# Transformer block: windowed attention, then ternary-weight feed-forward with low-rank term

A Trainium2 kernel in raw Bass, and a series of changes to it. Each change is traced through the code, then its result is given.

The kernel walks 32 steps of 256 rows, and each engine runs its own queue through iterations -2 to 34 of 32 slots. `due` places the work of a step at a slot of some iteration. `prologue` places one-time work, such as preparing the feed-forward weights in eight pieces, on a slot count that starts at 0 in iteration -2. Steps 0 and 1 keep their natural rows in `x_first` and are normalized and turned on chip; later steps load `xa` first with natural rows for the statistics and then with the transposed input. Engines and DMAs are ordered only by semaphore counts, so a version must keep each count unambiguous and must not put a wait ahead of the work in its own queue that leads to it.

## The inputs

The reference program's inputs, by name, type and shape:

~~~text
L0_attn_x: float32 [8, 1024, 512]
L0_attn_Wq: float32 [512, 512]
L0_attn_bq: float32 [512]
L0_attn_Wk: float32 [512, 512]
L0_attn_bk: float32 [512]
L0_attn_Wv: float32 [512, 512]
L0_attn_bv: float32 [512]
L0_attn_Wo: float32 [512, 512]
L0_attn_bo: float32 [512]
L0_ffn_fast_b: float32 [16, 16]
L0_ffn_w_fc: float32 [2048, 512]
L0_ffn_w_proj: float32 [512, 2048]
L0_ffn_u: float32 [2048, 16]
L0_ffn_v: float32 [16, 512]
L0_ffn_gate: float32 []
~~~

## The kernel

This version passes the check below. Parts that the changes do not touch are left out, as marked.

~~~python
from contextlib import ExitStack
import concourse.bass as bass
from concourse import mybir
P = 128
BATCH, SEQ, D = 8, 1024, 512
HEADS, HD = 16, 32
HIDDEN, RANK = 2048, 16
WINDOW = 256
STEP = 256
TILES = STEP // P
PER_SEQ = SEQ // STEP
NSTEP = BATCH * PER_SEQ
KD = D // P
KH = HIDDEN // P
GROUP = P // HD
NGROUP = HEADS // GROUP
SLOTS = NGROUP * TILES * GROUP
NKC = WINDOW // P + 1
WIN = NKC * P
RING = 2 * STEP
ST = 3 * HD
HALF = GROUP * TILES // 2
KAPPA = 2.0 ** 15
QK_BITS = 11
LR = 6 * RANK
EXP_LN_SET = "natural_log_exp_and_others"
EPS = 1e-5
XS = 2.0 ** 11
NEG = -1e38
F32, F16, BF16, U32 = mybir.dt.float32, mybir.dt.float16, mybir.dt.bfloat16, mybir.dt.uint32
ALU, ACT, AX = mybir.AluOpType, mybir.ActivationFunctionType, mybir.AxisListType
NAT_SLOT, XT_SLOT = {22: 0}, {39: 0}
A_STATS, STAT_OUT, STAT_IN = {36: 0, 38: 1}, {41: 0}, {44: 0}
A_NORM, A_SPLIT = {46: 0, 48: 1}, {50: 0, 52: 1}
QK_SLOT = {25: (0, 0), 29: (0, 1), 31: (1, 0), 33: (1, 1), 39: (2, 0), 41: (2, 1), 47: (3, 0), 49: (3, 1)}
V_SLOT = {35: (0, 0), 37: (0, 1), 43: (1, 0), 45: (1, 1)}
STACK_SLOT = {21: 0, 29: 1, 37: 2, 44: 3}
XR_SLOT = {19: 0, 20: 1}
WO_SLOT = {18: (0, 0), 19: (0, 1), 21: (1, 0), 23: (1, 1)}
Y_NORM, B_STATS, B_NORM = {23: 0, 27: 1}, {26: 0, 30: 1}, {28: 0, 32: 1}
Z_SLOT = {40: 0}
FF1_SLOT = {44 + 2 * m: m for m in range(8)}
FF2_PIECES = 4
FF2_SLOT = {59: (0, 0), 60: (0, 1), 62: (0, 2), 64: (0, 3), 66: (1, 0), 68: (1, 1), 70: (1, 2), 74: (1, 3)}
PIECES = 8
QK_EARLY = ({25: (0, 0), 26: (0, 1), 27: (1, 0), 28: (1, 1), 29: (2, 0), 30: (2, 1), 64: (3, 0), 65: (3, 1)},
            {39: (0, 0), 40: (0, 1), 41: (1, 0), 42: (1, 1), 43: (2, 0), 44: (2, 1), 45: (3, 0), 46: (3, 1)})
V_EARLY = ({66: (0, 0), 67: (0, 1), 68: (1, 0), 69: (1, 1)}, {47: (0, 0), 48: (0, 1), 49: (1, 0), 50: (1, 1)})
FIRST_STACK = {35: 0, 37: 1, 39: 2, 75: 3}
SECOND_X, VALUE_SCALE, WO_SCALE = 24, 25, 62
PIECE_SLOT = {58: 0, 64: 1, 69: 2, 76: 3, 81: 4, 88: 5, 94: 6, 100: 7}
PIECE_LOAD = {78: 4, 85: 5, 90: 6, 97: 7}
CONST_SLOT = {86: 0, 89: 1, 91: 2, 92: 3, 93: 4, 94: 5, 113: 6, 115: 7}
BEGIN, DRAIN = -2, 3
LAG_EXP, LAG_PARTS, LAG_SHIFT, LAG_PLACE = 1, 2, 4, 5
LAG_T, LAG_TEXP, LAG_MASK, LAG_PV, LAG_OT_HI, LAG_OT_LO = 12, 13, 14, 16, 17, 18
def need(eng, sem, value):
    if isinstance(value, int) and value <= 0:
        return
    eng.wait_ge(sem, value)
def settled_wait(eng, consts, sem, value):
    if not isinstance(value, int):
        value = eng.to_reg(value)
    eng.wait_ge(consts, 1)
    eng.wait_ge(sem, value)
class Iteration:
    def __init__(self, t, p):
        self.t, self.p = t, p
    def has(self, k):
        return not isinstance(self.t, int) or 0 <= self.t + k < NSTEP
    def step(self, k):
        return self.t + k, (self.p + k) % PER_SEQ
def run_iterations(eng, body):
    for t in range(BEGIN, NSTEP + DRAIN):
        body(Iteration(t, t % PER_SEQ))
def due(it, table, slot, lag, base, early=None, late=0):
    for back in range(3):
        if it.has(base - back):
            t, p = it.step(base - back)
            at = slot - lag + back * SLOTS
            entry = early[t].get(at - late) if early and t < 2 else table.get(at)
            if entry is not None:
                yield t, p, entry
def prologue(it, table, slot, lag):
    entry = table.get((it.t - BEGIN) * SLOTS + slot - lag)
    if entry is not None:
        yield entry
def lagged(it, slot, lag):
    j = slot - lag
    back = 0 if j >= 0 else 1
    return (it.has(-back), *it.step(-back), j + back * SLOTS)
def block_of(j):
    return j // (TILES * GROUP), j // GROUP % TILES, j % GROUP
# ... lines 94 to 98 left out
def tiles_before(t, p):
    return t * 28 - (0, 12, 8, 4)[p]
def tiles_through(t, p, hg):
    if isinstance(t, int) and t < 0:
        return 0
    return tiles_before(t, p) + tile_of(p, 2 * GROUP * hg + 2 * GROUP - 1)[3] + 1
def group_of(tile):
    seq, n = divmod(tile, 112)
    p, n = (0, 2 * n) if n < 16 else (1 + (n - 16) // 32, (n - 16) % 32)
    return (seq * PER_SEQ + p) * NGROUP + n // (2 * GROUP)
def key_chunks(p, qc):
    c = p * TILES + qc
    return [(i, c - NKC + 1 + i) for i in range(NKC) if c - NKC + 1 + i >= 0]
def steps(nc, A, W, out):
    with ExitStack() as ctx:
        def sb(name, shape, dt):
            return ctx.enter_context(nc.sbuf_tensor(name, shape, dt))
        def bank(name):
            return ctx.enter_context(nc.psum_tensor(name, [P, 512], F32))
        def sem(name):
            return ctx.enter_context(nc.semaphore(name))
# ... lines 120 to 128 left out
        V = sb("V", [P, SEQ // P, D], F32)
        NSM, NPT = 3, 12
# ... lines 131 to 139 left out
        PT = sb("PT", [P, NPT, 3, P], F32)
        OT = sb("OT", [P, 2, NGROUP, STEP], F16)
# ... lines 142 to 153 left out
        rows_hop = nc.dram_tensor("rows_hop", (2, STEP, 2), F32, kind="Internal").ap()
        x2_hop = nc.dram_tensor("x2_hop", (2, TILES, P, D), F32, kind="Internal").ap()
        qk_hop = nc.dram_tensor("qk_hop", (NGROUP, P, 4 * STEP), F16, kind="Internal").ap()
# ... lines 157 to 192 left out
        x_raw = xa[:].rearrange("p i d -> p (i d)").rearrange("p (k n) -> p k n", k=KD)
        x_first = V[:, 4:8].rearrange("p (t i) d -> p t i d", t=2)
        x_bank = (Tb, Ob)
        def natural_of(t):
            return x_first[:, t] if t < 2 else xa
        def split_source(t, i):
            return x_bank[i][:, :].rearrange("p (k n) -> p k n", k=KD) if t < 2 else x_raw[:, :, i * P:(i + 1) * P]
        def turned_of(t):
            return OT if t == 1 else xT
        names = """w_in0 w_in1 w_in2 w_in3 small0 small1 pool_ready key_rows w_hi w_lo w_scale col_max turned_max
            max_read qk_consts attn_consts f_in0 f_in1 f_in2 f_in3 f_in4 f_in5 f_in6 f_in7 f_sums f_mask f_block f_back neg_ready
            dve_step fac_done pool_step fb6_done vp_full pow_in_done pow_done s2_ready s2_full s2_done u_ready u_block u_back
            xn_in0 xn_in1 xn_in2 xt_in a_nat x_block a_st a_mv a_ve a_rs stat_out stat_in a_sub a_xn a_xh a_xl
            A_full Q_free V_free qk_hi_done qk_lo_done qk_out0 qk_out1 qk_out2 qk_out3 stacked0 stacked1 stacked2 stacked3
            S_full S_done S_exp lse_done isum_done shift_cd shift_a shift_b parts_hi parts_done shift_turned shift_done
            T_full T_exp T_masked PV_done OT_hi OT_lo
            xr_in0 xr_in1 y_st y_mv y_ve y_rs y_n x1_done b_st b_mv b_ve b_rs b_xn b_turned x2_out0 x2_out1 x2_in0 x2_in1 b_xh b_xl
            C_full C_free z_hi z_r1 z_mid z_done F_full0 F_full1 F_free0 F_free1 r2_hi r2_sq r2_lo
            c_st c_mv c_ve c_rs c_n c_out stored0 stored1""".split()
        M = {n: sem(n) for n in names}
        column_bank = (Fb[0], Fb[0], Fb[0], Ob, Cb)
        def x2_blocks(part, i):
            return x2T[:, part, :, i * P:(i + 1) * P].rearrange("p k (a j) -> p k a j", a=GROUP)
        def landed(i):
            return r32[:, i].rearrange("p (a k j) -> p k a j", a=GROUP, k=KD)
        def w_part(w, a):
            return W["w"][:, w, :, a].rearrange("p c k n -> p c (k n)")
        NA = 6
        NC = 3
        NF = 5
        def qk_pos(t, hg):
            return hg if t < 2 else (0, 1, 3, 5)[hg]
        def v_pos(t, i):
            return 4 + i if t < 2 else (2, 4)[i]
        def a_bank(t, pos):
            return Cb if t < 2 and pos % 2 else Ab
# ... lines 229 to 239 left out
                pe.wait_ge(M["V_free"], t * TILES)
            elif t or pos > 1:
                need(pe, *a_freed(t, pos - (2 if t < 2 else 1)))
        def xrow(ap, t, i):
            if isinstance(t, int):
                r0 = t * STEP + i * P
                return ap[r0:r0 + P, :]
            return ap[bass.ds(t * STEP + i * P, P), :]
        block = ctx.enter_context(nc.Block())
        @block.sync
        def _(sp):
            def load_natural(t):
                if t > 2:
                    sp.wait_ge(M["a_xl"], t * TILES)
                rows = A["x"][t * STEP:(t + 1) * STEP, :].rearrange("(i p) d -> p i d", p=P)
                sp.dma_start(natural_of(t)[:], rows).then_inc(M[f"xn_in{min(t, 2)}"], 16)
            def load_turned(t):
                sp.wait_ge(M["a_mv"], (t + 1) * TILES)
                sp.dma_start(x_raw.rearrange("p k n -> p (k n)"), A["xt"][t]).then_inc(M["xt_in"], 16)
            def rows_out(t):
                sp.wait_ge(M["a_rs"], t + 1)
                need(sp, M["stat_in"], (t - 3) * 16)
                sp.dma_start(rows_hop[t % 2].rearrange("(i p) c -> p i c", p=P), amv[:, t % 2]).then_inc(M["stat_out"], 16)
            def rows_in(t):
                sp.wait_ge(M["stat_out"], (t - 1) * 16)
                need(sp, M["a_xn"], (t - 2) * TILES)
                src = rows_hop[t % 2].rearrange("(o s) c -> o (s c)", o=1).to_broadcast([P, 2 * STEP])
                sp.dma_start(xrows[:].rearrange("p s c -> p (s c)"), src).then_inc(M["stat_in"], 16)
            def x2_out(t, i):
                sp.wait_ge(M["b_turned"], t * TILES + i + 1)
# ... lines 270 to 274 left out
            def x2_in(t, i):
                sp.wait_ge(M[f"x2_out{i}"], (t + 1) * GROUP * 16)
                need(sp, M["r2_lo"], t * (KH // 2) - 1 + i if t else 0)
                sp.dma_start(r32[:, i], x2_hop[t % 2, i]).then_inc(M[f"x2_in{i}"], 16)
            def weights():
                def load_weight(w):
                    sp.dma_start(w_raw[w], A[("Wq", "Wk", "Wv", "Wo")[w]]).then_inc(M[f"w_in{w}"], 16)
                load_natural(0)
                load_weight(0)
                for k, name in enumerate(("bq", "bk")):
                    sp.dma_start(bqk[:, k, :], A[name]).then_inc(M["small0"], 16)
                load_weight(1)
                load_natural(1)
                load_weight(2)
                sp.dma_start(W["bv"][:], A["bv"].rearrange("(a d) -> a d", a=1).to_broadcast([P, D])).then_inc(M["small1"], 16)
                sp.dma_start(W["bo"][:], A["bo"].rearrange("(a d) -> a d", a=1).to_broadcast([P, D])).then_inc(M["small1"], 16)
                sp.dma_start(u_in, A["u"].rearrange("(m p) r -> p m r", p=P)).then_inc(M["small1"], 16)
                sp.dma_start(v_in, A["v"]).then_inc(M["small1"], 16)
                sp.dma_start(fbT, A["fast_b"]).then_inc(M["small1"], 16)
                sp.dma_start(gate, A["gate"].rearrange("(a b) -> a b", a=1).to_broadcast([P, 1])).then_inc(M["small1"], 16)
                load_weight(3)
                load_natural(2)
            def place_shift(t, p, hg):
                n = t * NGROUP + hg
                if n == 0:
                    sp.wait_ge(M["key_rows"], 3)
                sp.wait_ge(M["shift_turned"], n + 1)
                need(sp, M["T_full"], tiles_through(t - 1, (p - 1) % PER_SEQ, hg))
                rows = turned[ST:ST + 2 * GROUP].rearrange("p (o a) n -> p o (a n)", o=1)
                sp.dma_start(QK3[ST:ST + 2 * GROUP, hg * GROUP:(hg + 1) * GROUP, 0, :],
                             rows.to_broadcast([2 * GROUP, GROUP, STEP])).then_inc(M["shift_done"], 16)
            def stage(t, hg):
                sp.wait_ge(M["qk_hi_done"], t * NGROUP + hg + 1)
                sp.wait_ge(M["qk_lo_done"], t * NGROUP + hg + 1)
                need(sp, M[f"stacked{hg}"], t * 6 * 16)
                sp.dma_start(qk_hop[hg], qkp[:, hg % 2].rearrange("p w a n -> p (w a n)")).then_inc(M[f"qk_out{hg}"], 16)
            def stack(t, p, hg):
                ring = 1 + p % (RING // STEP)
                sp.wait_ge(M[f"qk_out{hg}"], (t + 1) * 16)
                need(sp, M["T_full"], tiles_through(t - 1, (p - 1) % PER_SEQ, hg))
                pieces = qk_hop[hg].rearrange("(r i) (j n) -> i r j n", r=GROUP, n=STEP)
                for term, parts_of in enumerate(((0, 2), (0, 3), (1, 2))):
                    for block, j in zip((0, ring), parts_of):
                        sp.dma_start(QK3[term * HD:(term + 1) * HD, hg * GROUP:(hg + 1) * GROUP, block, :],
                                     pieces[:, :, j]).then_inc(M[f"stacked{hg}"], 16)
            def body(it):
                for s in range(SLOTS):
# ... lines 322 to 326 left out
                            rows_in(t)
                    for t, p, _ in due(it, STAT_OUT, s, 0, 3):
                        if t > 1:
                            rows_out(t)
                    for t, p, i in due(it, B_NORM, s, 3, -1):
                        x2_in(t, i)
                    for t, p, i in due(it, B_NORM, s, 1, -1):
                        x2_out(t, i)
                    for t, p, _ in due(it, XT_SLOT, s, 0, 3):
                        if t > 1:
                            load_turned(t)
                    for t, p, _ in due(it, NAT_SLOT, s, 0, 3):
                        if t > 2:
                            load_natural(t)
                    for hg in prologue(it, FIRST_STACK, s, 0):
                        stack(0, 0, hg)
                    for t, p, (hg, w) in due(it, QK_SLOT, s, 4, 2, QK_EARLY, 3):
                        if w == 1:
                            stage(t, hg)
                    for t, p, hg in due(it, STACK_SLOT, s, 0, 1):
                        if t > 0:
                            stack(t, p, hg)
                    for t, p, (i, piece) in due(it, FF2_SLOT, s, 6, -1):
                        if piece == FF2_PIECES - 1:
                            sp.wait_ge(M["c_out"], t * TILES + i + 1)
# ... lines 352 to 362 left out
        def _(pe):
            def turn_columns(k, cols):
                pe.wait_ge(M["col_max"], k + 1)
                need(pe, M["max_read"], k)
                if k == 3:
                    pe.wait_ge(M["a_xl"], 2 * TILES)
                for j, c in enumerate(cols):
                    mm = pe.transpose(column_bank[k][:, j * P:(j + 1) * P], c.to_broadcast([P, P]), idf)
                mm.then_inc(M["turned_max"], 1)
            def turn_x(t, i):
                pe.wait_ge(M["a_nat"], t * TILES + i + 1)
                need(pe, M["a_xl"], t * TILES)
                for k in range(KD):
                    mm = pe.transpose(x_bank[i][:, k * P:(k + 1) * P], x_first[:, t, i, k * P:(k + 1) * P], idf)
                mm.then_inc(M["x_block"], 1)
            def weights():
                pe.wait_ge(M["pool_ready"], 2)
# ... lines 380 to 382 left out
                turn_columns(1, [red[:, c:c + 1] for c in range(1, 4)])
            def turn_piece(n, q):
                g = 4 * n + q
                pe.wait_ge(M["f_mask"], g + 1)
                if g == 0:
                    pe.wait_ge(M["pool_ready"], 3)
                    pe.wait_ge(M["neg_ready"], 1)
                    pe.wait_ge(M["max_read"], 3)
                need(pe, M["f_back"], g - 1)
                for j in range(KD):
                    for w, sign in enumerate((idh, idn)):
                        mm = pe.matmul(Fb[g % 2][:, j * P:(j + 1) * P], f_masks[g % 4][:, w, j * P:(j + 1) * P], sign,
                                       start=(w == 0), stop=(w == 1), skip_group_check=True)
                mm.then_inc(M["f_block"], 1)
            def turn_factors(h):
                pe.wait_ge(M["u_ready"], 1)
                if h == 0:
                    pe.wait_ge(M["pool_ready"], 4)
                    pe.wait_ge(M["max_read"], 5)
                else:
                    pe.wait_ge(M["u_back"], 1)
                for j in range(8):
                    mm = pe.transpose(Cb[:, :].bitcast(BF16)[:, j * P:(j + 1) * P], u_stack[:, 8 * h + j], idb)
                mm.then_inc(M["u_block"], 1)
# ... lines 407 to 419 left out
            def scores(t, p, j):
                hg, qc, r = block_of(j)
                h = hg * GROUP + r
                if qc == 0 and r == 0:
                    pe.wait_ge(M[f"stacked{hg}"], (t + 1) * 6 * 16)
                need(pe, M["S_done"], t * SLOTS + j - 1)
                kc = key_chunks(p, qc)
                runs = []
                for place, c in kc:
                    if runs and (c % (RING // P)) == runs[-1][1] + runs[-1][2]:
                        runs[-1][2] += 1
                    else:
                        runs.append([place, c % (RING // P), 1])
                for place, slot, n in runs:
                    mm = pe.matmul(Sb[j % 2][:, place * P:(place + n) * P], Q3[0:ST, h, qc * P:(qc + 1) * P],
                                   K3[0:ST, h, slot * P:(slot + n) * P], start=True, stop=True,
                                   skip_group_check=True)
                mm.then_inc(M["S_full"], 1)
# ... lines 438 to 451 left out
            def weighted_values(t, p, hg):
                last = tile_of(p, 8 * hg + 2 * GROUP - 1)[3]
                pe.wait_ge(M["T_masked"], tiles_before(t, p) + last + 1)
                need(pe, M["OT_lo"], t * NGROUP + hg)
                pe.wait_ge(M["V_free"], (t + 1) * TILES)
                now, past = p * TILES, (p - 1) * TILES
                spans = [(now, 0, 0, STEP, 0), (now + 1, 2, P, P, 0)]
                if p:
                    spans = [(past + 1, 1, 0, STEP, GROUP), (past, 0, 0, P, GROUP)] + spans
                for k, (c, blk, q0, width, back) in enumerate(spans):
                    for r in range(GROUP):
                        h = hg * GROUP + r
                        n = tiles_before(t, p) + last - back - GROUP + 1 + r
                        src = PT[:, n % NPT].rearrange("p b n -> p (b n)")
                        mm = pe.matmul(Ob[r * HD:(r + 1) * HD, q0:q0 + width], V[:, c, h * HD:(h + 1) * HD],
                                       src[:, blk * P:blk * P + width], start=(k == 0),
                                       stop=(k == len(spans) - 1), skip_group_check=True)
                mm.then_inc(M["PV_done"], 1)
# ... lines 470 to 477 left out
            def values(t, i, half):
                if half == 0:
                    if t == 0:
                        pe.wait_ge(M["w_lo"], 3)
                    a_wait(pe, t, v_pos(t, i))
                    pe.wait_ge(M["a_xl"], t * TILES + i + 1)
                cols = slice(half * D // 2, (half + 1) * D // 2)
                mm = product3(a_bank(t, v_pos(t, i))[:, cols].rearrange("p (c n) -> p c n", c=2),
# ... lines 486 to 489 left out
            def queries_keys(t, hg, w):
                if t == 0 and hg == 0:
                    pe.wait_ge(M["w_lo"], w + 1)
                if w == 0:
                    a_wait(pe, t, qk_pos(t, hg))
                    pe.wait_ge(M["a_xl"], (t + 1) * TILES)
                mm = product3(a_bank(t, qk_pos(t, hg))[:, w * STEP:(w + 1) * STEP],
                              lambda a, k: W["w"][:, w, hg, a, k, :],
# ... lines 498 to 563 left out
            def body(it):
                for s in range(SLOTS):
                    for k in prologue(it, CONST_SLOT, s, -1):
                        if k == 0:
                            low_rank_weights()
                    for k in prologue(it, CONST_SLOT, s, 1):
                        if k == 0:
                            turn_columns(4, [red[:, 8:9], vss[:, 0:1]])
                        if k == 6:
                            output_scales()
                    for k in prologue(it, {WO_SCALE: 3}, s, 4):
                        turn_columns(k, [red[:, c:c + 1] for c in range(6, 8)])
                    for k in prologue(it, {VALUE_SCALE: 2}, s, 2):
                        turn_columns(k, [red[:, 4:5]])
                    for t in prologue(it, {SECOND_X: 1}, s, 4):
                        for i in range(TILES):
                            turn_x(t, i)
                    for h in range(2):
                        for k in prologue(it, CONST_SLOT, s, 4 + 2 * h):
                            if k == 5:
                                turn_factors(h)
                    if it.has(0):
                        scores(it.t, it.p, s)
                    for q in range(4):
                        for n in prologue(it, PIECE_SLOT, s, 7 + q):
                            turn_piece(n, q)
                    ok, t, p, i = lagged(it, s, LAG_PV)
                    if ok and i % 8 == 7:
                        weighted_values(t, p, i // 8)
                    for t, p, m in due(it, FF1_SLOT, s, 1, -1):
                        hidden_low_rank(t, m)
                    for t, p, (i, half) in due(it, V_SLOT, s, 0, 2, V_EARLY):
                        values(t, i, half)
                    for t, p, (hg, w) in due(it, QK_SLOT, s, 0, 2, QK_EARLY):
                        queries_keys(t, hg, w)
                    for t, p, (i, half) in due(it, WO_SLOT, s, 0, -1):
                        out_projection(t, i, half)
                    for t, p, _ in due(it, Z_SLOT, s, 0, -1):
# ... lines 602 to 612 left out
        def _(act):
            c_score, c_q, c_k = (act.alloc_register(n) for n in ("c_score", "c_q", "c_k"))
            def weight_hi(w):
                act.wait_ge(M["w_scale"], w + 1)
                act.activation(w_part(w, 0), w_raw[w].rearrange("p (c i) -> p c i", c=KD), ACT.Identity,
                               scale=sW[:, w:w + 1]).then_inc(M["w_hi"], 1)
# ... lines 619 to 629 left out
            def load_piece(n):
                if n > 3:
                    act.wait_ge(M["f_mask"], 4 * n - 4)
                src = (A["w_fc"].rearrange("(m p) i -> p m i", p=P)[:, 4 * n:4 * n + 4, :] if n < 4 else
                       A["w_proj"].rearrange("(c p) (m i) -> p c m i", p=P, m=4)[:, n - 4])
                act.dma_start(f_raw[n].rearrange("p (m i) -> p m i", m=4), src).then_inc(M[f"f_in{n}"], 16)
            def take_piece(n, q):
                g = 4 * n + q
                act.wait_ge(M["f_block"], g + 1)
                if n < 4:
                    dst, src = W["t1"][:, g].rearrange("p k n -> p (k n)"), Fb[g % 2][:, :]
                else:
                    dst, src = W["t2"][:, 4 * q:4 * q + 4, (n - 4) * P:(n - 3) * P], Fb[g % 2][:, :].rearrange("p (m n) -> p m n", m=4)
                act.activation(dst, src, ACT.Copy).then_inc(M["f_back"], 1)
# ... lines 644 to 686 left out
            def a_hi(t, i):
                if t < 2:
                    act.wait_ge(M["x_block"], t * TILES + i + 1)
                else:
                    act.wait_ge(M["a_xn"], (t - 2) * TILES + i + 1)
                    act.wait_ge(M["A_full"], t * NA if t > 2 else NA)
                cols = slice(i * P, (i + 1) * P)
                act.activation(turned_of(t)[:, 0, :, cols], split_source(t, i), ACT.Copy).then_inc(M["a_xh"], 1)
            def qk_bias(t, hg):
                act.wait_ge(M["A_full"], t * NA + qk_pos(t, hg) + 1)
# ... lines 697 to 708 left out
            def z_first(t):
                act.wait_ge(M["C_full"], (t + 1) * NC)
                act.activation(z_h[:], Cb[0:LR, 0:STEP], ACT.Copy).then_inc(M["z_hi"], 1)
            def z_second(t):
                act.wait_ge(M["z_r1"], t + 1)
                act.activation(z_m[:], z_r[:], ACT.Copy).then_inc(M["z_mid"], 1)
# ... lines 715 to 728 left out
            def body(it):
                for s in range(SLOTS):
# ... lines 731 to 741 left out
                        square_hi(t, m)
                    for t, p, i in due(it, A_SPLIT, s, 0, 3):
                        if t > 1:
                            a_hi(t, i)
                    for t in prologue(it, {SECOND_X: 1}, s, 5):
                        for i in range(TILES):
                            a_hi(t, i)
                    for w in prologue(it, {VALUE_SCALE: 2}, s, 4):
                        weight_hi(w)
                    for n in prologue(it, PIECE_LOAD, s, 0):
                        load_piece(n)
                    for q in range(4):
                        for n in prologue(it, PIECE_SLOT, s, 8 + q):
                            take_piece(n, q)
                    for h in range(2):
                        for k in prologue(it, CONST_SLOT, s, 5 + 2 * h):
                            if k == 5:
                                take_factors(h)
                    for w in prologue(it, {WO_SCALE: 3}, s, 9):
                        weight_hi(w)
                    for q in range(4):
                        for n in prologue(it, PIECE_SLOT, s, q):
                            piece_sums(n, q)
                    for t, p, i in due(it, B_NORM, s, 6, -1):
                        b_hi(t, i)
# ... lines 767 to 779 left out
        def _(v):
# ... lines 781 to 785 left out
            def leading_power(c0, c1):
                then(v.tensor_scalar(p2[:, c0:c1].bitcast(U32), bnd[:, c0:c1].bitcast(U32), 0x7F800000, None,
                                     ALU.bitwise_and))
            def inverse_powers(c0, c1, least=1e-20):
                then(v.tensor_scalar(bnd[:, c0:c1], bnd[:, c0:c1], least, None, ALU.max))
                leading_power(c0, c1)
                then(v.reciprocal(inv[:, c0:c1], p2[:, c0:c1]))
            def read_columns(k, dst, j0, j1, op):
                v.wait_ge(M["turned_max"], k + 1)
                return v.tensor_reduce(dst, column_bank[k][:, j0 * P:j1 * P].rearrange("p (j n) -> p j n", n=P), AX.X, op)
            def weight_max(w, col):
                v.wait_ge(M[f"w_in{w}"], 16)
                return v.tensor_reduce(red[:, col:col + 1], w_raw[w], AX.X, ALU.max, apply_absolute_value=True)
            def weight_scale(w, col):
                then(v.tensor_scalar(bnd[:, w:w + 1], redA[:, col:col + 1], 2.0 ** -14, 1e-24, ALU.mult, ALU.max))
                leading_power(w, w + 1)
                v.reciprocal(sW[:, w:w + 1], p2[:, w:w + 1]).then_inc(M["w_scale"], 1)
# ... lines 803 to 820 left out
            def value_consts():
                c = W["c"]
                v.wait_ge(M["small1"], 6 * 16)
                then(v.tensor_reduce(redA[:, 5:6], W["bv"][:], AX.X, ALU.max, apply_absolute_value=True))
                then(v.scalar_tensor_tensor(bnd[:, 6:7], redA[:, 4:5], 1.01 * D, redA[:, 5:6], ALU.mult, ALU.add))
                inverse_powers(6, 7)
                v.scalar_tensor_tensor(c[:, 2:3], inv[:, 6:7], 2.0 ** 14 / XS, p2[:, 2:3], ALU.mult, ALU.mult)
                then(v.tensor_scalar(W["bv"][:], W["bv"][:], inv[:, 6:7], 2.0 ** 14, ALU.mult, ALU.mult))
            def value_max():
                weight_max(2, 4).then_inc(M["col_max"], 1)
            def value_scale():
                read_columns(2, redA[:, 4:5], 0, 1, ALU.max).then_inc(M["max_read"], 1)
                v.wait_ge(M["max_read"], 3)
                weight_scale(2, 4)
# ... lines 835 to 841 left out
            def output_scale():
                read_columns(3, redA[:, 6:8], 0, 2, ALU.max).then_inc(M["max_read"], 1)
                v.wait_ge(M["max_read"], 4)
                weight_scale(3, 6)
                then(v.scalar_tensor_tensor(W["c"][:, 4:5], p2[:, 6:7], 2.0 ** -14, p2[:, 3:4], ALU.mult, ALU.mult))
            def weights():
# ... lines 848 to 850 left out
                for i in range(TILES):
                    a_rows(0, i)
                read_columns(0, redA[:, 0:1], 0, 1, ALU.max).then_inc(M["max_read"], 1)
                v.wait_ge(M["max_read"], 1)
                weight_scale(0, 0)
# ... lines 856 to 858 left out
                for i in range(TILES):
                    a_lo(0, i)
                read_columns(1, redA[:, 1:4], 0, 3, ALU.max).then_inc(M["max_read"], 1)
                v.wait_ge(M["max_read"], 2)
                weight_scale(1, 1)
# ... lines 864 to 868 left out
            def thresholds(n):
                s, h, w, c0 = (s1, h1, 4, 4 * n) if n < 4 else (s2, h2, 1, n - 4)
                v.wait_ge(M["f_sums"], n + 1)
                if n >= 4:
                    then(v.tensor_reduce(s2[:, c0:c0 + 1], s2p[:, 4 * c0:4 * c0 + 4], AX.X, ALU.add))
                then(v.tensor_scalar(s[:, c0:c0 + w], s[:, c0:c0 + w], w / (4.0 * D), EPS, ALU.mult, ALU.max))
                v.tensor_scalar(h[:, 0, c0:c0 + w], s[:, c0:c0 + w], -0.5, None, ALU.mult)
                then(v.tensor_scalar(h[:, 1, c0:c0 + w], s[:, c0:c0 + w], 0.5, None, ALU.mult))
# ... lines 877 to 883 left out
            def ffn_consts(k):
                c = W["c"]
                if k == 0:
                    then(v.tensor_reduce(red[:, 8:9], s1, AX.X, ALU.max))
                    v.wait_ge(M["vp_full"], 1)
                    then(v.tensor_copy(vp.rearrange("p k c -> p (k c)"), Cb[:, 0:KD * LR]))
                    then(v.tensor_tensor(vsq, vp[:, :, 0:RANK], vp[:, :, 0:RANK], ALU.mult))
                    v.tensor_reduce(vss[:, 0:1], vsq, AX.XY, ALU.add).then_inc(M["col_max"], 1)
                if k == 1:
                    read_columns(4, redA[:, 8:9], 0, 1, ALU.max)
                    read_columns(4, vss[:, 1:2], 1, 2, ALU.add).then_inc(M["max_read"], 1)
                    v.wait_ge(M["max_read"], 5)
                    v.tensor_tensor(pow_in[:, 0:1], redA[:, 7:8], vss[:, 1:2], ALU.mult)
                    v.scalar_tensor_tensor(g23[:, 0:1], gate, -1.0, gate, ALU.mult, ALU.max)
                    v.tensor_copy(pow_in[:, 1:2], vss[:, 1:2]).then_inc(M["pow_in_done"], 1)
                if k == 2:
# ... lines 900 to 921 left out
            def masked_scores(t, p, j):
# ... lines 923 to 928 left out
                v.tensor_tensor_reduce(Sm[:, j % NSM, c0:WIN], Sb[j % 2][:, c0:WIN], W["mask"][:, c0:WIN],
                                       W["c"][:, 3:4], 3e38, ALU.add, ALU.min,
                                       nmax[:, hg % 2, j % 8:j % 8 + 1]).then_inc(M["S_done"], 1)
            def turn_shift(t, hg):
# ... lines 933 to 937 left out
                ins.then_inc(M["shift_turned"], 1)
            def out_lo(t, hg):
                v.wait_ge(M["OT_hi"], t * NGROUP + hg + 1)
                v.tensor_tensor(OT[:, 1, hg, :], Ob[:, 0:STEP], OT[:, 0, hg, :], ALU.subtract).then_inc(M["OT_lo"], 1)
            def ln_stats(k, row, x, n):
                v.bn_stats(lnst[:, row, :], x).then_inc(M[k + "_st"], 1)
                settled_wait(v, W["consts"], M[k + "_st"], n + 1)
                v.bn_aggr(lnmv[:, row, :], lnst[:, row, :]).then_inc(M[k + "_mv"], 1)
                v.wait_ge(M[k + "_mv"], n + 1)
            def a_stats(t, i):
                n = t * TILES + i
                if i == 0:
                    v.wait_ge(M[f"xn_in{min(t, 2)}"], max(t - 1, 1) * 16)
                    need(v, M["stat_out"], (t - 3) * 16)
                v.bn_stats(lnst[:, 0, :], natural_of(t)[:, i, :]).then_inc(M["a_st"], 1)
                v.wait_ge(M["a_st"], n + 1)
                v.bn_aggr(amv[:, t % 2, i, :], lnst[:, 0, :]).then_inc(M["a_mv"], 1)
                v.wait_ge(M["a_mv"], n + 1)
                if i == TILES - 1:
                    v.tensor_scalar(ave[:, t % 2, :], amv[:, t % 2, :, 1], EPS, XS ** -2, ALU.add,
                                    ALU.mult).then_inc(M["a_ve"], 1)
            def a_rows(t, i):
                v.wait_ge(M["a_rs"], t + 1)
                x = x_first[:, t, i]
                v.tensor_scalar(x, x, amv[:, t, i, 0:1], amv[:, t, i, 1:2], ALU.subtract, ALU.mult).then_inc(M["a_nat"], 1)
            def a_lo(t, i):
                v.wait_ge(M["a_xh"], t * TILES + i + 1)
                cols = slice(i * P, (i + 1) * P)
                v.tensor_tensor(turned_of(t)[:, 1, :, cols], split_source(t, i), turned_of(t)[:, 0, :, cols],
                                ALU.subtract).then_inc(M["a_xl"], 1)
            def v_evacuate(t, p, i):
                v.wait_ge(M["A_full"], t * NA + v_pos(t, i) + 1)
# ... lines 970 to 1013 left out
            def b_lo(t, i):
                v.wait_ge(M["b_xh"], t * TILES + i + 1)
                v.tensor_tensor(x2_blocks(1, i), landed(i), x2_blocks(0, i), ALU.subtract).then_inc(M["b_xl"], 1)
# ... lines 1017 to 1045 left out
            def body(it):
                for s in range(SLOTS):
# ... lines 1048 to 1097 left out
                    for t in prologue(it, {SECOND_X: 1}, s, 0):
                        for i in range(TILES):
                            a_stats(t, i)
                    for w in prologue(it, {VALUE_SCALE: 2}, s, 0):
                        value_max()
                    for t in prologue(it, {SECOND_X: 1}, s, 2):
                        for i in range(TILES):
                            a_rows(t, i)
                    for w in prologue(it, {VALUE_SCALE: 2}, s, 3):
                        value_scale()
                    for t in prologue(it, {SECOND_X: 1}, s, 6):
                        for i in range(TILES):
                            a_lo(t, i)
                    for w in prologue(it, {VALUE_SCALE: 2}, s, 6):
                        weight_lo(w)
                    for w in prologue(it, {VALUE_SCALE: 2}, s, 8):
                        value_consts()
                    for w in prologue(it, {WO_SCALE: 3}, s, 0):
                        output_max()
                    for w in prologue(it, {WO_SCALE: 3}, s, 6):
                        output_scale()
                    for w in prologue(it, {WO_SCALE: 3}, s, 10):
                        weight_lo(w)
                    for n in prologue(it, PIECE_SLOT, s, 4):
                        thresholds(n)
                    for q in range(4):
                        for n in prologue(it, PIECE_SLOT, s, 5 + q):
                            ternary(n, q)
                    for k in prologue(it, CONST_SLOT, s, 0):
                        ffn_consts(k)
            weights()
            run_iterations(v, body)
        @block.gpsimd
        def _(g):
            def rstd(k, row, n):
                g.wait_ge(M[k + "_ve"], n + 1)
                g.tensor_tensor(lnrs[:, row, 0:1], lnve[:, row, :], W["nhalf"][:], ALU.pow).then_inc(M[k + "_rs"], 1)
            zero = g.to_reg(0.0)
            def a_rstd(t):
                g.wait_ge(M["a_ve"], t + 1)
                g.tensor_tensor(amv[:, t % 2, :, 1], ave[:, t % 2, :], W["nhalf"][:].to_broadcast([P, TILES]),
                                ALU.pow).then_inc(M["a_rs"], 1)
            def a_norm(t, i):
                n = (t - 2) * TILES + i
                g.wait_ge(M["stat_in"], (t - 1) * 16)
                g.wait_ge(M["xt_in"], (t - 1) * 16)
                x = x_raw[:, :, i * P:(i + 1) * P]
                mean, rs = (xrows[:, i * P:(i + 1) * P, c].rearrange("p (k n) -> p k n", k=1).to_broadcast([P, KD, P])
                            for c in range(2))
                g.tensor_tensor(x, x, mean, ALU.subtract).then_inc(M["a_sub"], 1)
                g.wait_ge(M["a_sub"], n + 1)
                g.tensor_tensor(x, x, rs, ALU.mult).then_inc(M["a_xn"], 1)
            def weights():
                g.memset(W["nhalf"][:], -0.5).then_inc(W["consts"], 1)
# ... lines 1152 to 1162 left out
                g.tensor_copy(idb, idf).then_inc(M["pool_ready"], 1)
                a_rstd(0)
                m0, m2 = W["mask"][:, 0:P], W["mask"][:, WIN - P:WIN]
                g.affine_select(out=m0, in_=m0, compare_op=ALU.is_gt, fill=NEG, base=0,
                                pattern=[[1, P]], channel_multiplier=-1)
                g.affine_select(out=m2, in_=m2, compare_op=ALU.is_ge, fill=NEG, base=0,
                                pattern=[[-1, P]], channel_multiplier=1)
                for col, group in ((0, 3), (1, 5)):
                    zs = W["zsel"][:, col:col + 1]
                    last = g.affine_select(out=zs, in_=zs, compare_op=ALU.is_ge, fill=0.0, base=-group * RANK,
                                           pattern=[[0, 1]], channel_multiplier=1)
                last.then_inc(M["pool_ready"], 1)
                for part in range(2):
                    last = g.affine_select(out=W["ksel"][:], in_=W["ksel"][:], compare_op=ALU.not_equal, fill=KAPPA,
                                           base=-ST - part * GROUP, pattern=[[-1, GROUP]], channel_multiplier=1)
                    last.then_inc(M["key_rows"], 1)
                    g.wait_ge(M["key_rows"], part + 1)
                g.memset(QK3[ST:P, :, 0, :], 0.0)
                for h in range(HEADS):
                    r = h % GROUP
                    last = g.tensor_copy(QK3[ST:P, h, 1:, :].rearrange("p b n -> p (b n)"),
                                         W["ksel"][ST:P, r:r + 1].to_broadcast([P - ST, RING]))
                last.then_inc(M["key_rows"], 1)
                g.wait_ge(M["key_rows"], 3)
                a_rstd(1)
                g.wait_ge(M["qk_consts"], 1)
            def low_rank_factors(k):
                def step(ins, n):
                    ins.then_inc(M["pool_step"], 1)
                    g.wait_ge(M["pool_step"], n)
                if k == 4:
                    g.wait_ge(M["fac_done"], 1)
                    step(g.tensor_tensor(u_sc, u_in, fac.rearrange("p (m o) -> p m o", o=1).to_broadcast([P, KH, RANK]),
                                         ALU.mult), 1)
                    step(g.tensor_copy(u_part[:, 0], u_sc), 2)
                    step(g.tensor_tensor(u_r, u_sc, u_part[:, 0], ALU.subtract), 3)
                if k == 5:
                    g.memset(u_stack[:, :, LR:P], 0.0)
                    step(g.tensor_copy(u_part[:, 1], u_r), 4)
                    step(g.tensor_tensor(u_part[:, 2], u_r, u_part[:, 1], ALU.subtract), 5)
                    for n, part in enumerate((0, 1, 2, 0, 1, 0)):
                        last = g.tensor_copy(u_stack[:, :, n * RANK:(n + 1) * RANK], u_part[:, part])
                    last.then_inc(M["u_ready"], 1)
# ... lines 1206 to 1250 left out
            def body(it):
                for s in range(SLOTS):
# ... lines 1253 to 1258 left out
                    for t, p, i in due(it, A_STATS, s, 2, 3):
                        if t > 1 and i == TILES - 1:
                            a_rstd(t)
                    for t, p, i in due(it, A_NORM, s, 0, 3):
                        if t > 1:
# ... lines 1264 to 1290 left out
def build(nc, A, out):
    with ExitStack() as ctx:
        def sb(name, shape, dt):
            return ctx.enter_context(nc.sbuf_tensor(name, shape, dt))
        W = {
# ... lines 1296 to 1308 left out
            "consts": ctx.enter_context(nc.semaphore("consts_ready")),
        }
        steps(nc, A, W, out)
def kernel(**inputs):
# ... lines 1313 to 1317 left out
    for name, a in inputs.items():
# ... lines 1319 to 1326 left out
        if short == "x":
# ... lines 1328 to 1330 left out
            A["xt"] = nc.dram_tensor("in_xt", xt.shape, mybir.dt.from_np(xt.dtype), kind="ExternalInput").ap()
# ... lines 1332 to 1334 left out
        A[short] = nc.dram_tensor(f"in_{short}", a.shape, mybir.dt.from_np(a.dtype), kind="ExternalInput").ap()
    out = nc.dram_tensor("out_0", (BATCH * SEQ, D), F32, kind="ExternalOutput").ap()
# ... lines 1337 to 1340 left out
~~~

## The check

Each version is built for the chip and then run in the instruction-level simulator with its race detector on. The run must end, and the outputs must be finite and agree with the reference within bounds. A version can fail by a data race (a PSUM bank conflict among them), a semaphore race, a deadlock, NaN or inf, wrong values, a read of memory that it has not written, or a refusal by the build. The simulator fills memory that was never written with NaN and refuses most reads of bytes that still belong to an earlier tile.

## Change 1, to the kernel above

~~~diff
--- before.py
+++ after.py
@@ -202,7 +202,7 @@
         names = """w_in0 w_in1 w_in2 w_in3 small0 small1 pool_ready key_rows w_hi w_lo w_scale col_max turned_max
             max_read qk_consts attn_consts f_in0 f_in1 f_in2 f_in3 f_in4 f_in5 f_in6 f_in7 f_sums f_mask f_block f_back neg_ready
             dve_step fac_done pool_step fb6_done vp_full pow_in_done pow_done s2_ready s2_full s2_done u_ready u_block u_back
-            xn_in0 xn_in1 xn_in2 xt_in a_nat x_block a_st a_mv a_ve a_rs stat_out stat_in a_sub a_xn a_xh a_xl
+            xn_in0 xn_in1 xt_in a_nat x_block a_st a_mv a_ve a_rs stat_out stat_in a_sub a_xn a_xh a_xl
             A_full Q_free V_free qk_hi_done qk_lo_done qk_out0 qk_out1 qk_out2 qk_out3 stacked0 stacked1 stacked2 stacked3
             S_full S_done S_exp lse_done isum_done shift_cd shift_a shift_b parts_hi parts_done shift_turned shift_done
             T_full T_exp T_masked PV_done OT_hi OT_lo
@@ -249,10 +249,10 @@
         @block.sync
         def _(sp):
             def load_natural(t):
-                if t > 2:
+                if t > 1:
                     sp.wait_ge(M["a_xl"], t * TILES)
                 rows = A["x"][t * STEP:(t + 1) * STEP, :].rearrange("(i p) d -> p i d", p=P)
-                sp.dma_start(natural_of(t)[:], rows).then_inc(M[f"xn_in{min(t, 2)}"], 16)
+                sp.dma_start(natural_of(t)[:], rows).then_inc(M[f"xn_in{t % 2}"], 16)
             def load_turned(t):
                 sp.wait_ge(M["a_mv"], (t + 1) * TILES)
                 sp.dma_start(x_raw.rearrange("p k n -> p (k n)"), A["xt"][t]).then_inc(M["xt_in"], 16)
@@ -293,7 +293,6 @@
                 sp.dma_start(fbT, A["fast_b"]).then_inc(M["small1"], 16)
                 sp.dma_start(gate, A["gate"].rearrange("(a b) -> a b", a=1).to_broadcast([P, 1])).then_inc(M["small1"], 16)
                 load_weight(3)
-                load_natural(2)
             def place_shift(t, p, hg):
                 n = t * NGROUP + hg
                 if n == 0:
@@ -336,7 +335,7 @@
                         if t > 1:
                             load_turned(t)
                     for t, p, _ in due(it, NAT_SLOT, s, 0, 3):
-                        if t > 2:
+                        if t > 1:
                             load_natural(t)
                     for hg in prologue(it, FIRST_STACK, s, 0):
                         stack(0, 0, hg)
@@ -947,7 +946,7 @@
             def a_stats(t, i):
                 n = t * TILES + i
                 if i == 0:
-                    v.wait_ge(M[f"xn_in{min(t, 2)}"], max(t - 1, 1) * 16)
+                    v.wait_ge(M[f"xn_in{t % 2}"], (t // 2 + 1) * 16)
                     need(v, M["stat_out"], (t - 3) * 16)
                 v.bn_stats(lnst[:, 0, :], natural_of(t)[:, i, :]).then_inc(M["a_st"], 1)
                 v.wait_ge(M["a_st"], n + 1)
@@ -1172,6 +1171,7 @@
                     last = g.affine_select(out=zs, in_=zs, compare_op=ALU.is_ge, fill=0.0, base=-group * RANK,
                                            pattern=[[0, 1]], channel_multiplier=1)
                 last.then_inc(M["pool_ready"], 1)
+                a_rstd(1)
                 for part in range(2):
                     last = g.affine_select(out=W["ksel"][:], in_=W["ksel"][:], compare_op=ALU.not_equal, fill=KAPPA,
                                            base=-ST - part * GROUP, pattern=[[-1, GROUP]], channel_multiplier=1)
@@ -1184,7 +1184,6 @@
                                          W["ksel"][ST:P, r:r + 1].to_broadcast([P - ST, RING]))
                 last.then_inc(M["key_rows"], 1)
                 g.wait_ge(M["key_rows"], 3)
-                a_rstd(1)
                 g.wait_ge(M["qk_consts"], 1)
             def low_rank_factors(k):
                 def step(ins, n):
~~~

The change drops `xn_in2`, puts every natural x load on `xn_in0` or `xn_in1` by step parity, moves `load_natural(2)` from the opening loads to its `NAT_SLOT` turn, and runs `a_rstd(1)` earlier on the Pool queue. Two things are to be checked: whether each `a_stats` threshold counts exactly the loads through its own step, and whether `a_rstd(1)` can finish without anything the Pool queue issues later.

`load_natural` adds 16 to `xn_in0` for steps 0, 2, 4 and to `xn_in1` for steps 1, 3, 5, so through step t the semaphore holds `(t // 2 + 1) * 16`: 16, 16, 32, 32, 48. `a_stats` waits for that number on the same parity. The raise of `xn_in0` from 16 to 32 is `load_natural(2)`, called at iteration -1, slot 22, behind `a_xl >= 4`. The fourth `a_xl` increment is `a_lo(1, 1)` on the Vector queue, behind `a_stats(0)` and its wait for 16. `a_xl >= 6` guards step 3 and `a_xl >= 8` step 4 likewise, so each threshold is met only by loads through its own step.

`a_rstd(1)` waits for `a_ve >= 2`, given by `a_stats(1, 1)` at slot 24. That needs `xn_in1` at 16, from a load issued without a wait. Ahead of it on Vector, `a_rows(0, i)` needs `a_rs >= 1` from `a_rstd(0)`, which Pool issued earlier. Both printed `pool_ready` increments also precede the call. The `key_rows` work now behind it feeds Pool's own waits and `place_shift`, which the sync queue reaches after the opening loads. The call finishes.

Verdict: it passes the check.

Result: the version passed the check.

## Change 2, on top of change 1

~~~diff
--- before.py
+++ after.py
@@ -48,8 +48,8 @@
 V_EARLY = ({66: (0, 0), 67: (0, 1), 68: (1, 0), 69: (1, 1)}, {47: (0, 0), 48: (0, 1), 49: (1, 0), 50: (1, 1)})
 FIRST_STACK = {35: 0, 37: 1, 39: 2, 75: 3}
 SECOND_X, VALUE_SCALE, WO_SCALE = 24, 25, 62
-PIECE_SLOT = {58: 0, 64: 1, 69: 2, 76: 3, 81: 4, 88: 5, 94: 6, 100: 7}
-PIECE_LOAD = {78: 4, 85: 5, 90: 6, 97: 7}
+PIECE_SLOT = {34: 0, 60: 1, 66: 2, 73: 3, 80: 4, 87: 5, 95: 6, 103: 7}
+PIECE_LOAD = {75: 4, 82: 5, 89: 6, 96: 7}
 CONST_SLOT = {86: 0, 89: 1, 91: 2, 92: 3, 93: 4, 94: 5, 113: 6, 115: 7}
 BEGIN, DRAIN = -2, 3
 LAG_EXP, LAG_PARTS, LAG_SHIFT, LAG_PLACE = 1, 2, 4, 5
@@ -249,7 +249,7 @@
         @block.sync
         def _(sp):
             def load_natural(t):
-                if t > 1:
+                if t > 2:
                     sp.wait_ge(M["a_xl"], t * TILES)
                 rows = A["x"][t * STEP:(t + 1) * STEP, :].rearrange("(i p) d -> p i d", p=P)
                 sp.dma_start(natural_of(t)[:], rows).then_inc(M[f"xn_in{t % 2}"], 16)
@@ -293,6 +293,7 @@
                 sp.dma_start(fbT, A["fast_b"]).then_inc(M["small1"], 16)
                 sp.dma_start(gate, A["gate"].rearrange("(a b) -> a b", a=1).to_broadcast([P, 1])).then_inc(M["small1"], 16)
                 load_weight(3)
+                load_natural(2)
             def place_shift(t, p, hg):
                 n = t * NGROUP + hg
                 if n == 0:
@@ -335,7 +336,7 @@
                         if t > 1:
                             load_turned(t)
                     for t, p, _ in due(it, NAT_SLOT, s, 0, 3):
-                        if t > 1:
+                        if t > 2:
                             load_natural(t)
                     for hg in prologue(it, FIRST_STACK, s, 0):
                         stack(0, 0, hg)
~~~

The change shifts the `PIECE_SLOT` and `PIECE_LOAD` tables and issues `load_natural(2)` again among the opening loads, without the `a_xl` wait, on the parity semaphore. Two things are to be checked: whether `xn_in0` at 16 shows that the step-0 load has landed, and whether each `load_piece` gets its `f_mask` count from work that precedes it in every queue.

In the sync engine's `weights`, `load_natural(0)` is the first load and `load_natural(2)` the last. With the guard now `t > 2` neither waits for anything, and both add 16 to `xn_in0`. `a_stats(0, 0)` waits for `xn_in0 >= 16`. The Trainium skill's page "DMA: Bandwidth & Descriptors" says that a DMA's 16 is the sum of single increments from engines that finish independently, and that a later DMA on the same semaphore can fill the count of an earlier one. Fifteen increments of step 0 and one of step 2 make 16 while part of `x_first[:, 0]` has not landed. The update from 16 to 32 has no order after the Vector wait, so 16 does not show that step 0 is in.

`load_piece(4)` to `load_piece(7)` stand at slots 75, 82, 89 and 96 and ask `f_mask` for 12, 16, 20 and 24. The `ternary` calls with those counts stand at 74, 81, 88 and 95, and each piece's `piece_sums` ends five slots before them. That place holds.

The ambiguous wait on `xn_in0` is met in the opening work, and a chip can read `x_first` too early there.

Verdict: it fails with a semaphore race.

Result: the version failed with a semaphore race.

~~~text
SemaphoreRace: SP (I-66) increments semaphore 143:xn_in0 from 16 to 32 and is not ordered after DVE (I-34634)'s wait for it >= 16, which can be met by SP (I-52) (incremented it to 16) and also by this update: on hardware the wait may pass after either.
~~~

## Change 3, on top of change 1

This one passes the check and is taken as given; some later changes start from it.

~~~diff
--- before.py
+++ after.py
@@ -48,8 +48,8 @@
 V_EARLY = ({66: (0, 0), 67: (0, 1), 68: (1, 0), 69: (1, 1)}, {47: (0, 0), 48: (0, 1), 49: (1, 0), 50: (1, 1)})
 FIRST_STACK = {35: 0, 37: 1, 39: 2, 75: 3}
 SECOND_X, VALUE_SCALE, WO_SCALE = 24, 25, 62
-PIECE_SLOT = {58: 0, 64: 1, 69: 2, 76: 3, 81: 4, 88: 5, 94: 6, 100: 7}
-PIECE_LOAD = {78: 4, 85: 5, 90: 6, 97: 7}
+PIECE_SLOT = {34: 0, 60: 1, 66: 2, 73: 3, 80: 4, 87: 5, 95: 6, 103: 7}
+PIECE_LOAD = {75: 4, 82: 5, 89: 6, 96: 7}
 CONST_SLOT = {86: 0, 89: 1, 91: 2, 92: 3, 93: 4, 94: 5, 113: 6, 115: 7}
 BEGIN, DRAIN = -2, 3
 LAG_EXP, LAG_PARTS, LAG_SHIFT, LAG_PLACE = 1, 2, 4, 5
@@ -202,7 +202,7 @@
         names = """w_in0 w_in1 w_in2 w_in3 small0 small1 pool_ready key_rows w_hi w_lo w_scale col_max turned_max
             max_read qk_consts attn_consts f_in0 f_in1 f_in2 f_in3 f_in4 f_in5 f_in6 f_in7 f_sums f_mask f_block f_back neg_ready
             dve_step fac_done pool_step fb6_done vp_full pow_in_done pow_done s2_ready s2_full s2_done u_ready u_block u_back
-            xn_in0 xn_in1 xt_in a_nat x_block a_st a_mv a_ve a_rs stat_out stat_in a_sub a_xn a_xh a_xl
+            xn_in0 xn_in1 xn_in2 xt_in a_nat x_block a_st a_mv a_ve a_rs stat_out stat_in a_sub a_xn a_xh a_xl
             A_full Q_free V_free qk_hi_done qk_lo_done qk_out0 qk_out1 qk_out2 qk_out3 stacked0 stacked1 stacked2 stacked3
             S_full S_done S_exp lse_done isum_done shift_cd shift_a shift_b parts_hi parts_done shift_turned shift_done
             T_full T_exp T_masked PV_done OT_hi OT_lo
@@ -577,15 +577,15 @@
                     for t in prologue(it, {SECOND_X: 1}, s, 4):
                         for i in range(TILES):
                             turn_x(t, i)
+                    for q in range(4):
+                        for n in prologue(it, PIECE_SLOT, s, 6 + q):
+                            turn_piece(n, q)
                     for h in range(2):
                         for k in prologue(it, CONST_SLOT, s, 4 + 2 * h):
                             if k == 5:
                                 turn_factors(h)
                     if it.has(0):
                         scores(it.t, it.p, s)
-                    for q in range(4):
-                        for n in prologue(it, PIECE_SLOT, s, 7 + q):
-                            turn_piece(n, q)
                     ok, t, p, i = lagged(it, s, LAG_PV)
                     if ok and i % 8 == 7:
                         weighted_values(t, p, i // 8)
@@ -750,7 +750,7 @@
                     for n in prologue(it, PIECE_LOAD, s, 0):
                         load_piece(n)
                     for q in range(4):
-                        for n in prologue(it, PIECE_SLOT, s, 8 + q):
+                        for n in prologue(it, PIECE_SLOT, s, 7 + q):
                             take_piece(n, q)
                     for h in range(2):
                         for k in prologue(it, CONST_SLOT, s, 5 + 2 * h):
~~~

## Change 4, on top of change 3

~~~diff
--- before.py
+++ after.py
@@ -202,7 +202,7 @@
         names = """w_in0 w_in1 w_in2 w_in3 small0 small1 pool_ready key_rows w_hi w_lo w_scale col_max turned_max
             max_read qk_consts attn_consts f_in0 f_in1 f_in2 f_in3 f_in4 f_in5 f_in6 f_in7 f_sums f_mask f_block f_back neg_ready
             dve_step fac_done pool_step fb6_done vp_full pow_in_done pow_done s2_ready s2_full s2_done u_ready u_block u_back
-            xn_in0 xn_in1 xn_in2 xt_in a_nat x_block a_st a_mv a_ve a_rs stat_out stat_in a_sub a_xn a_xh a_xl
+            xn_in0 xn_in1 xt_in a_nat x_block a_st a_mv a_ve a_rs stat_out stat_in a_sub a_xn a_xh a_xl
             A_full Q_free V_free qk_hi_done qk_lo_done qk_out0 qk_out1 qk_out2 qk_out3 stacked0 stacked1 stacked2 stacked3
             S_full S_done S_exp lse_done isum_done shift_cd shift_a shift_b parts_hi parts_done shift_turned shift_done
             T_full T_exp T_masked PV_done OT_hi OT_lo
@@ -577,15 +577,15 @@
                     for t in prologue(it, {SECOND_X: 1}, s, 4):
                         for i in range(TILES):
                             turn_x(t, i)
-                    for q in range(4):
-                        for n in prologue(it, PIECE_SLOT, s, 6 + q):
-                            turn_piece(n, q)
                     for h in range(2):
                         for k in prologue(it, CONST_SLOT, s, 4 + 2 * h):
                             if k == 5:
                                 turn_factors(h)
                     if it.has(0):
                         scores(it.t, it.p, s)
+                    for q in range(4):
+                        for n in prologue(it, PIECE_SLOT, s, 7 + q):
+                            turn_piece(n, q)
                     ok, t, p, i = lagged(it, s, LAG_PV)
                     if ok and i % 8 == 7:
                         weighted_values(t, p, i // 8)
@@ -750,7 +750,7 @@
                     for n in prologue(it, PIECE_LOAD, s, 0):
                         load_piece(n)
                     for q in range(4):
-                        for n in prologue(it, PIECE_SLOT, s, 7 + q):
+                        for n in prologue(it, PIECE_SLOT, s, 8 + q):
                             take_piece(n, q)
                     for h in range(2):
                         for k in prologue(it, CONST_SLOT, s, 5 + 2 * h):
~~~

The change removes the unused `xn_in2`, puts `turn_piece` back after `scores` at lag 7, and puts `take_piece` back at lag 8, keeping the shifted piece tables. Two things are to be checked: whether the last `turn_piece` and `take_piece` calls come before the work of `CONST_SLOT` entries 6 and 7 that needs them, and whether each `load_piece` wait on `f_mask` can be met.

Piece 7 starts at slot 103. `thresholds(7)` is called at 107, `ternary(7, q)` at 108 to 111, `turn_piece(7, q)` at 110 to 113 and `take_piece(7, q)` at 111 to 114. `CONST_SLOT` puts entry 6 at 113 and entry 7 at 115. On Vector `ffn_consts(6)` at 113 stands behind `thresholds(7)` and `ternary(7, 3)`. On the Tensor queue `output_scales` is called at 114, behind the last turn at 113. That turn, g = 31, needs `f_back >= 30`, given by `take_piece(7, 1)` at 112. `take_piece(7, 3)` at 114 needs `f_block >= 32`, given by the turn at 113, and so waits for nothing of entries 6 and 7.

`load_piece` asks for `4 * n - 4` masks: 12 at slot 75, 16 at 82, 20 at 89, 24 at 96. The `ternary` calls with those counts stand at 74, 81, 88 and 95, and their `piece_sums` end at 69, 76, 83 and 90, ahead on Activation. `f_masks[g % 4]` is refilled at 5 + q by g, in slots after g - 4 is turned: mask 11, at 74, follows turn 7 at 70, which needs `f_mask >= 8`, from 68, and `f_back >= 6`, taken at 69. Each of these waits looks back.

Verdict: it passes the check.

Result: the version passed the check.

## Change 5, on top of change 3

~~~diff
--- before.py
+++ after.py
@@ -49,7 +49,7 @@
 FIRST_STACK = {35: 0, 37: 1, 39: 2, 75: 3}
 SECOND_X, VALUE_SCALE, WO_SCALE = 24, 25, 62
 PIECE_SLOT = {34: 0, 60: 1, 66: 2, 73: 3, 80: 4, 87: 5, 95: 6, 103: 7}
-PIECE_LOAD = {75: 4, 82: 5, 89: 6, 96: 7}
+PIECE_LOAD = {67: 4, 79: 5, 86: 6, 93: 7}
 CONST_SLOT = {86: 0, 89: 1, 91: 2, 92: 3, 93: 4, 94: 5, 113: 6, 115: 7}
 BEGIN, DRAIN = -2, 3
 LAG_EXP, LAG_PARTS, LAG_SHIFT, LAG_PLACE = 1, 2, 4, 5
@@ -202,7 +202,7 @@
         names = """w_in0 w_in1 w_in2 w_in3 small0 small1 pool_ready key_rows w_hi w_lo w_scale col_max turned_max
             max_read qk_consts attn_consts f_in0 f_in1 f_in2 f_in3 f_in4 f_in5 f_in6 f_in7 f_sums f_mask f_block f_back neg_ready
             dve_step fac_done pool_step fb6_done vp_full pow_in_done pow_done s2_ready s2_full s2_done u_ready u_block u_back
-            xn_in0 xn_in1 xn_in2 xt_in a_nat x_block a_st a_mv a_ve a_rs stat_out stat_in a_sub a_xn a_xh a_xl
+            xn_in0 xn_in1 xt_in a_nat x_block a_st a_mv a_ve a_rs stat_out stat_in a_sub a_xn a_xh a_xl
             A_full Q_free V_free qk_hi_done qk_lo_done qk_out0 qk_out1 qk_out2 qk_out3 stacked0 stacked1 stacked2 stacked3
             S_full S_done S_exp lse_done isum_done shift_cd shift_a shift_b parts_hi parts_done shift_turned shift_done
             T_full T_exp T_masked PV_done OT_hi OT_lo
~~~

The change moves the `PIECE_LOAD` entries from 75, 82, 89 and 96 to 67, 79, 86 and 93, and removes the unused `xn_in2`. Two things are to be checked: whether the `f_mask` count `load_piece(4)` waits for needs no `piece_sums` call queued behind it on the Activation engine, and whether the later loads' `f_mask` waits can be met before the `take_piece` calls behind them.

One Activation slot runs `load_piece`, then `take_piece`, then `piece_sums`. `load_piece(4)` now stands at slot 67 and waits for `f_mask >= 12`, the count after `ternary(2, 3)`. Piece 2 starts at 66, so its `piece_sums` calls for q = 1, 2, 3, at 67, 68 and 69, are queued behind that wait, while `thresholds(2)` at Vector slot 70 needs `f_sums >= 3`.

The `take_piece` calls close a shorter circle. Piece 1 starts at 60, so `take_piece(1, 0)` also belongs to slot 67, behind the load, and `f_back` stays at the 4 of piece 0. `turn_piece(1, 2)`, g = 6, stands at Tensor slot 68 ahead of `scores` and needs `f_back >= 5`. With it stopped, `Sb` is not refilled, the `masked_scores` call that reads it stops Vector, and `ternary(2, q)` at 71 to 74 is never reached. Activation waits for Vector, Vector for Tensor, Tensor for Activation.

`load_piece(5)` to `load_piece(7)`, at 79, 86 and 93, ask for counts that `ternary` completes at 81, 88 and 95, two slots after them. They are queued behind `load_piece(4)`, so the run stops before any of them.

Verdict: it deadlocks.

Result: the version deadlocked.

~~~text
DeadlockException: Deadlock detected!
simulate(): machine quiescent with 39 timeline(s) still parked — deadlock:
  core 0 I-25725: parked on SemWait { wait: SyncWait { sync_type: semaphore, id: 126, ant_name: Some("f_mask"), wait_mode: sem_ge_imm, wait_value: Some(12), wait_reg: None }, receive_overhead_ns: 4 }
  core 0 I-3339: parked on DeviceAcquire { device: Engine { engine: PE, component: WAIT_STAGE }, role: OTHER, parts: DeviceParts { mask: 65535, mode: 0 } }
  core 0 I-3339: parked on SemWait { wait: SyncWait { sync_type: semaphore, id: 128, ant_name: Some("f_back"), wait_mode: sem_ge_imm, wait_value: Some(5), wait_reg: None }, receive_overhead_ns: 29 }
  core 0 I-3340: parked on DeviceAcquire { device: Engine { engine: PE, component: WAIT_STAGE }, role: OTHER, parts: DeviceParts { mask: 65535, mode: 0 } }
[cut]
~~~

## Change 6, on top of change 1

~~~diff
--- before.py
+++ after.py
@@ -48,8 +48,8 @@
 V_EARLY = ({66: (0, 0), 67: (0, 1), 68: (1, 0), 69: (1, 1)}, {47: (0, 0), 48: (0, 1), 49: (1, 0), 50: (1, 1)})
 FIRST_STACK = {35: 0, 37: 1, 39: 2, 75: 3}
 SECOND_X, VALUE_SCALE, WO_SCALE = 24, 25, 62
-PIECE_SLOT = {58: 0, 64: 1, 69: 2, 76: 3, 81: 4, 88: 5, 94: 6, 100: 7}
-PIECE_LOAD = {78: 4, 85: 5, 90: 6, 97: 7}
+PIECE_SLOT = {34: 0, 60: 1, 66: 2, 73: 3, 80: 4, 87: 5, 95: 6, 103: 7}
+PIECE_LOAD = {75: 4, 82: 5, 89: 6, 96: 7}
 CONST_SLOT = {86: 0, 89: 1, 91: 2, 92: 3, 93: 4, 94: 5, 113: 6, 115: 7}
 BEGIN, DRAIN = -2, 3
 LAG_EXP, LAG_PARTS, LAG_SHIFT, LAG_PLACE = 1, 2, 4, 5
@@ -1184,6 +1184,7 @@
                                          W["ksel"][ST:P, r:r + 1].to_broadcast([P - ST, RING]))
                 last.then_inc(M["key_rows"], 1)
                 g.wait_ge(M["key_rows"], 3)
+                a_rstd(1)
                 g.wait_ge(M["qk_consts"], 1)
             def low_rank_factors(k):
                 def step(ins, n):
~~~

The change shifts the `PIECE_SLOT` and `PIECE_LOAD` tables and adds a second `a_rstd(1)` call after the `key_rows` wait, beside the earlier one. Two things are to be checked: whether the shifted `load_piece` calls can have their `f_mask` waits met, and whether an `a_rs` value of t + 1 still means that `a_rstd(t)` has written its `amv` rows.

`load_piece(4)` to `load_piece(7)` are called at slots 75, 82, 89 and 96 and ask `f_mask` for 12, 16, 20 and 24. The `ternary` calls that complete those counts are at 74, 81, 88 and 95, and their `piece_sums` calls end at 69, 76, 83 and 90, ahead of the loads on Activation. Those waits can be met.

`a_rs` counts one increment for each `a_rstd` call. The earlier call of `a_rstd(1)` brings it to 2 after writing `amv[:, 1, :, 1]`, and `a_rows(1, i)` at slot 26 passes `a_rs >= 2` and reads `amv[:, 1, i]`. The added call, after `g.wait_ge(M["key_rows"], 3)`, waits only for `a_ve >= 2`. That increment ends `a_stats(1, 1)` at slot 24, ahead of `a_rows(1, 0)` on Vector. No `a_nat` wait stands between the two calls on Pool, so the second write to `amv` is unordered against those reads.

It writes equal values, which alone would breach only the simulator's rule. But `a_rs` is then 3 with `a_rstd(2)` still to come, so t + 1 no longer names step t: `rows_out(2)` can send a variance on a chip. That is iteration 0 work, behind the clash over step 1's rows.

Verdict: it fails with a data race.

Result: the version failed with a data race.

~~~text
RaceCondition: Single-core race (core 0)
WRITE(amv) without proper synchronization with prior op READ(amv) which is DVE instruction #40, but this WRITE is only synchronized with DVE instructions through #38.
Prior Instruction I-34708 : DVE TensorScalarPtr wait:S[a_rs]>=2 out=[dt.float32@V_set+3072:[[4096, 128], [1, 512]]] in=[dt.float32@V_set+3072:[[4096, 128], [1, 512]], dt.float32@amv_set+4:[[8, 128], [1, 1]], dt.float32@amv_set+5:[[8, 128], [1, 1]]] op0=AluOpType.subtract reverse0=False op1=AluOpType.mult reverse1=False apply_transpose=False is_tensor_scalar_addr=False is_scalar_tensor_tensor=False is_tensor_tensor_scan=False negate_second_output=False  update:S[a_nat]++1
[cut]
~~~

## Change 7, on top of change 3

~~~diff
--- before.py
+++ after.py
@@ -202,7 +202,7 @@
         names = """w_in0 w_in1 w_in2 w_in3 small0 small1 pool_ready key_rows w_hi w_lo w_scale col_max turned_max
             max_read qk_consts attn_consts f_in0 f_in1 f_in2 f_in3 f_in4 f_in5 f_in6 f_in7 f_sums f_mask f_block f_back neg_ready
             dve_step fac_done pool_step fb6_done vp_full pow_in_done pow_done s2_ready s2_full s2_done u_ready u_block u_back
-            xn_in0 xn_in1 xn_in2 xt_in a_nat x_block a_st a_mv a_ve a_rs stat_out stat_in a_sub a_xn a_xh a_xl
+            xn_in0 xn_in1 xt_in a_nat x_block a_st a_mv a_ve a_rs stat_out stat_in a_sub a_xn a_xh a_xl
             A_full Q_free V_free qk_hi_done qk_lo_done qk_out0 qk_out1 qk_out2 qk_out3 stacked0 stacked1 stacked2 stacked3
             S_full S_done S_exp lse_done isum_done shift_cd shift_a shift_b parts_hi parts_done shift_turned shift_done
             T_full T_exp T_masked PV_done OT_hi OT_lo
@@ -293,6 +293,7 @@
                 sp.dma_start(fbT, A["fast_b"]).then_inc(M["small1"], 16)
                 sp.dma_start(gate, A["gate"].rearrange("(a b) -> a b", a=1).to_broadcast([P, 1])).then_inc(M["small1"], 16)
                 load_weight(3)
+                load_natural(2)
             def place_shift(t, p, hg):
                 n = t * NGROUP + hg
                 if n == 0:
~~~

The change adds `load_natural(2)` at the end of the sync engine's opening loads, keeping its `a_xl` wait and the `NAT_SLOT` call, and removes the unused `xn_in2`. Two things are to be checked: whether `a_xl` reaches its count with no later sync-queue work, and whether `xn_in0` at 32 means that no load into `xa` is outstanding when `a_stats(2)` reads it.

The new `load_natural(2)` ends the opening loads and waits for `a_xl >= 4`, the count after `a_lo(1, 1)` at prologue slot 30 on Vector. That rests on `turn_x` at 28, `a_hi` at 29, `a_rows` at 26 and `a_rstd(1)`, fed by loads issued before it. The first `stage` call in the sync queue is due at slot 33. The wait is met, and `xn_in0` rises from 16 to 32.

The `NAT_SLOT` call still has `t > 1`, so at iteration -1, slot 22, `load_natural(2)` runs again. Its `a_xl >= 4` already holds, and it sends a second DMA into `xa` that takes `xn_in0` to 48. `a_stats(2, 0)` waits for `(2 // 2 + 1) * 16`, which is 32, the count of step 0 and the first copy. Its `bn_stats` reads `xa` with the second DMA possibly still writing it.

The bytes are equal, but nothing orders that DMA before `load_turned(2)` either, and the Trainium skill's page "DMA: Bandwidth & Descriptors" gives no write order between two DMAs on one queue. `a_stats(4)` would also find its 48 before its own load. The read of `xa` in step 2 comes first.

Verdict: it fails with a data race.

Result: the version failed with a data race.

~~~text
RaceCondition: Single-core race (core 0)
READ(xa) without proper synchronization with prior op WRITE(xa) that updates xn_in0 to 48, but this READ only waited on xn_in0 >= 32. The prior op is SDMA packets on HWDGE queue of SP (qSPDynamicHW) engines 0,1,2,3,4,5,6,7,8,9,10,11,12,13,14,15 (#36 on engine 0).
Prior Instruction I-99 :  SP DMACopy wait:S[a_xl]>=4 out=[dt.float32@xa_set:[[1024, 128], [512, 2], [1, 512]]] in=[dt.float32@in_x_set+262144:[[512, 128], [65536, 2], [1, 512]]] queue=qSPDynamicHW mode=Copy oob_is_err=True cce_op=AluOpType.bypass single_packet=False ant_dge_precooked=True  update:S[xn_in0]+=16
Current Instruction I-34800 : DVE BNStats wait:S[xn_in0]>=32 out=[dt.float32@lnst_set:[[24, 128], [1, 6]]] in=[dt.float32@xa_set:[[1024, 128], [1, 512]]]  update:S[a_st]++1
~~~
